# A change to a kernel

A Trainium2 kernel in raw Bass. Each change is traced through the code before it is run; then its result is given, and at the end why.

## The inputs

The reference program's inputs, by name, type and shape:

~~~text
L0_attn_x: float32 [2, 1024, 256]
L0_attn_W_K: float32 [16, 128, 256]
L0_attn_W_Q: float32 [16, 128, 256]
L0_attn_W_V: float32 [16, 128, 256]
L0_attn_W_O: float32 [256, 2048]
L0_ffn_router_weight: float32 [32, 256]
L0_ffn_e_score_correction_bias: float32 [32]
L0_ffn_gate_proj: float32 [32, 128, 256]
L0_ffn_up_proj: float32 [32, 128, 256]
L0_ffn_down_proj: float32 [32, 256, 128]
L0_ffn_shared_gate: float32 [256, 256]
L0_ffn_shared_up: float32 [256, 256]
L0_ffn_shared_down: float32 [256, 256]
~~~

## The kernel

This version passes the check below. Parts that the changes do not touch are left out, as marked.

~~~python
import concourse.bass as bass
import numpy as np
from concourse import mybir
from contextlib import ExitStack
F32 = mybir.dt.float32
F32R = mybir.dt.float32r
BF16 = mybir.dt.bfloat16
ALU = mybir.AluOpType
ACT = mybir.ActivationFunctionType
AX = mybir.AxisListType
P = 128
B, S, D = 2, 1024, 256
H, DH = 16, 128
E, I, SI = 32, 128, 256
G, TOPG, TOPK = 8, 4, 8
SCALE = 2.5
EPS = 1e-5
MASKED = -1.0e30
NEVER = -3.0e38
ND = D // P
NT = S // P
NQ = 512
NC = S // NQ
BC = NQ // P
PAIRS = H // 2
EX = E + SI // I
PAIR = """
# ... lines 28 to 33 left out
START = """
# ... lines 35 to 37 left out
MIDDLE = """
# ... lines 39 to 44 left out
ROUTE = """
# ... lines 46 to 51 left out
LAST = """
# ... lines 53 to 57 left out
def items(order):
    return [(w[0], *(int(i) for i in w[1:].split(".")), *([0] * ("." not in w))) for w in order.split()]
PROJ = [(1, "q", 0), (1, "k", 0), (1, "q", 1), (1, "k", 1),
        (0, "q", 0), (0, "k", 0), (0, "q", 1), (0, "k", 1)] + [(None, "v", n) for n in range(NT // 2)]
NX = len(PROJ)
X_OWN = 4
ROWS = 2 * NT
TRS = 2 * (BC + NT)
BANKED = TRS + 2 * 2 * NC
NP = B * PAIRS
STATS, APPLY = 2 * BC + 1, BC + 4
TILES = 96
PT = TILES // 2
WORD = 16
BIG = 16384.0
RING, WC = 8, 6 * D
WH = WC // 2
GU = 2 * ND * I
PRE = 4
NS = B * NT
NTASK = NS + B * PT
TASKS = [("s", 0, NT), ("m", 0, PT), ("m", 1, PT), ("s", 1, NT)]
TAIL = 36
COMBINE = NT + PT + 6
YQ, GATHERS, FLYING = 4, 32, 4
def task(g):
    for what, b, n in TASKS:
        if g < n:
            return what, b, g
        g -= n
def is_rows(g):
    return NT <= g < NT + B * PT
def step_items(n):
    result = [("A", n + 2, 0)] * (n + 2 < NTASK) + [("C", n, 0)]
    return result + [("E", n + 4, 0)] * is_rows(n + 4) + [("B", n + 1, 0)] * (n + 1 < NTASK)
def after_attention():
# ... lines 94 to 98 left out
    for n in range(TAIL):
        step = step_items(n)
        for at in (1, 3) if n < 12 else (2,):
            if extra:
                step.insert(at, extra.pop(0))
        result += step
    assert not extra
    return result
def tail_items():
    result, late = [], [("F", 1, i) for i in range(NT * TOPK)]
    for n in range(TAIL, NTASK):
        result += step_items(n)
        if n >= COMBINE and 2 * (n - COMBINE) < NT * TOPK:
            result += [("F", 0, 2 * (n - COMBINE)), ("F", 0, 2 * (n - COMBINE) + 1)]
        if n >= NT + B * PT:
            result += late[:8]
            del late[:8]
    return result + late
def woven(order, extra):
    result = list(order)
    for n, item in reversed(list(enumerate(extra))):
        result.insert((n + 1) * len(order) // (len(extra) + 1), item)
    return result
START, PAIR, MIDDLE = items(START), items(PAIR), items(MIDDLE)
ROUTE, LAST = items(ROUTE), items(LAST) + after_attention()
SLOTS = woven(PAIR, [("G", 0, n) for n in range(10)] + [("K", 0, 0), ("Q", 0, 0)])
DISPATCH = woven(PAIR, [("K", 0, n) for n in range(1, 19)])
def flat(t):
    return t[:, :, :].rearrange("p a b -> p (a b)")
def walk(order):
    count = {"TW": 0, "V": 0, "XYLMQJZ": 0}
    for kind, k, n in order:
        group = next((g for g in count if kind in g), None)
        yield kind, k, n, count.get(group)
        if group:
            count[group] += 1
def count_of(order, what):
    return next(m for *item, m in walk(order) if tuple(item) == what)
def t_count(k, n):
    return [0, BC, BC + NT, 2 * BC + NT][k] + n
def uses(order):
    return sum(kind in "XYLMQJZ" for kind, _, _ in order)
def runs():
    result, x_before = [], uses(START)
    for first, end, order in [(0, PAIRS - 1, PAIR), (PAIRS - 1, PAIRS, MIDDLE), (PAIRS, PAIRS + 1, ROUTE),
                              (PAIRS + 1, PAIRS + 2, SLOTS), (PAIRS + 2, PAIRS + 3, DISPATCH),
                              (PAIRS + 3, NP - 1, PAIR),
                              (NP - 1, NP, LAST)]:
        result.append((first, end, order, x_before))
        x_before += (end - first) * uses(order)
    return result
RUNS = runs()
X_ROUTE, X_SLOTS, X_LAST = RUNS[2][3], RUNS[3][3], RUNS[-1][3]
def each_pair(engine, pair, unroll_from=NP):
    for first, end, order, x_before in RUNS:
        b = first // PAIRS
        if end - first == 1 or first >= unroll_from:
            for p in range(first, end):
                pair(b, p, order, (p - first) * NX + x_before)
        else:
            with engine.Fori(first, end) as p:
                pair(b, p, order, (p - first) * NX + x_before)
def norm_of(order, half):
    return half + B * NC if order in (ROUTE, LAST) else half
def gathered(i):
    return i % NT, i // NT
def scored(k):
    return ((k + 1) // 2) % 2, (k + 1) % 2, k == 3
def width(r):
    return P * (r + 1)
def layer(nc, x, w_a, w_b, w_o, router, bias, experts, out):
    with ExitStack() as ctx:
        build(nc, ctx, x, w_a, w_b, w_o, router, bias, experts, out)
def build(nc, ctx, x, w_a, w_b, w_o, router, bias, experts, out):
    def sb(name, shape, dt=F32, until=ctx):
        return until.enter_context(nc.sbuf_tensor(name, shape, dt))
    def sem(name):
        return ctx.enter_context(nc.semaphore("s_" + name))
    ws = nc.dram_tensor("ws", [EX, P, WC], F32, kind="Internal").ap()
    xs = [nc.dram_tensor(f"xs_{b}", [TILES * P, D], F32, kind="Internal").ap() for b in range(B)]
    ys = [nc.dram_tensor(f"ys_{b}", [TILES * P, D], F32, kind="Internal").ap() for b in range(B)]
# ... lines 180 to 209 left out
    chosen, seen = sb("chosen", [P, NT, E], BF16), sb("seen", [P, NT + 1, E], BF16)
    slots = [sb(f"slots{b}", [P, NT, TOPK], mybir.dt.int32) for b in range(B)]
    ck = [sb(f"ck{b}", [P, NT, TOPK]) for b in range(B)]
    tiles, base, end = sb("tiles", [P, E]), sb("base", [P, E]), sb("end", [P, E])
    number_int = sb("number_int", [1, TILES], mybir.dt.int32)[:, :]
    number, owner = sb("number", [1, TILES]), sb("owner", [1, TILES])
    need = sb("need", [1, TOPK], mybir.dt.int32)
    owners = [sb(f"owners{b}", [1, TILES // WORD], mybir.dt.int32) for b in range(B)]
    bit, gain = sb("bit", [1, TILES]), sb("gain", [1, TILES])
    bits = sb("bits", [1, TILES // WORD])
    ends = [sb(f"ends{b}", [1, E], mybir.dt.int32) for b in range(B)]
    expT_b1, counts_b1 = raw_a[0:E, :], raw_b[:, 0:(NT + 1) * E]
    worst_by, worst = raw_b[0:NT * TOPK, 288:288 + P], raw_b[0:NT * TOPK, 416:417]
    worst_row, worst_of = raw_b[0:1, 424:424 + NT * TOPK], raw_b[0:1, 488:488 + TOPK]
    with ExitStack() as attention:
        split_to = [sb(f"split_to{n}", [P, WC], F32R, attention) for n in range(2)]
        raw = [sb(f"raw{n}", [P, WH], F32, attention) for n in range(2)]
        prob = [sb(f"prob{c}", [P, BC, NQ * (c + 1)], F32, attention) for c in range(NC)]
        pT_hi = [sb(f"pT_hi{n}", [P, NQ], F32R, attention) for n in range(3)]
        pT_lo = [sb(f"pT_lo{n}", [P, NQ], F32R, attention) for n in range(3)]
        v_hi = [sb(f"v_hi{a}", [P, NT, DH], F32R, attention) for a in range(2)]
        v_lo = [sb(f"v_lo{a}", [P, NT, DH], F32R, attention) for a in range(2)]
        v_raw = sb("v_raw", [P, NT, DH], F32, attention)
        q_hi = [sb(f"q_hi{a}", [P, S], F32R, attention) for a in range(2)]
        q_lo = [sb(f"q_lo{a}", [P, S], F32R, attention) for a in range(2)]
        k_hi = [sb(f"k_hi{a}", [P, S], F32R, attention) for a in range(2)]
        k_lo = [sb(f"k_lo{a}", [P, S], F32R, attention) for a in range(2)]
    with ExitStack() as routing:
        room_b0 = [sb(f"room{n}", [P, S], F32, routing) for n in range(3)]
        counts_b0 = sb("counts", [P, (NT + 1) * E], F32, routing)
        expT_b0 = sb("expT", [E, S], F32, routing)
    ring_cols = sb("ring", [P, RING * WC], F32R)
    ring = [ring_cols[:, n * WC:(n + 1) * WC] for n in range(RING)]
    later = sb("later", [P, 10 * D])
    with ExitStack() as routing:
        room_b1 = [sb(f"late_room{n}", [P, S], F32, routing) for n in range(3)]
    yg = [sb(f"yg{n}", [P, D])[:, :] for n in range(GATHERS // 2)]
    yg += [t[:, d, n * D:(n + 1) * D].bitcast(F32) for t in (xT_hi, xT_lo) for d in range(ND) for n in range(S // D)]
    xq = [sb(f"xq{n}", [P, 4, D])[:, :, :] for n in range(2)]
    xs_hi, xs_lo = [[t[:, n * NQ:(n + 1) * NQ] for n in range(2)] for t in (a_hi, a_lo)]
    sg, h = [[sb(f"{w}{n}", [P, 2 * I])[:, :] for n in range(2)] for w in ("sg", "h")]
    hT_hi, hT_lo = [[sb(f"hT_{w}{n}", [P, 2 * I], F32R)[:, :] for n in range(2)] for w in ("hi", "lo")]
    yq = [sb(f"yq{n}", [P, 4 * D])[:, :] for n in range(YQ)]
    rooms = [[r[:, :] for r in room_b0], [r[:, :] for r in room_b1]]
# ... lines 254 to 257 left out
    ps_s = [ctx.enter_context(nc.psum_tensor(f"ps_s{n}", [P, S], F32)) for n in range(2)]
    ps_t = [ctx.enter_context(nc.psum_tensor(f"ps_t{n}", [P, NQ], F32)) for n in range(2)]
    ps_z = ctx.enter_context(nc.psum_tensor("ps_z", [P, NQ], F32))
    ps_x = ctx.enter_context(nc.psum_tensor("ps_x", [P, NQ], F32))
# ... lines 262 to 264 left out
    ps_y = [ps_t[1][:, :], ps_z[:, :]]
    s_const, s_load = sem("const"), [sem(f"load{n}") for n in range(B * NT // 2)]
    s_in, s_router = sem("in"), sem("router")
    s_raw_a, s_raw_b = sem("raw_a"), sem("raw_b")
# ... lines 269 to 275 left out
    s_pv = sem("pv")
# ... lines 277 to 279 left out
    s_route, s_seen, s_slots, s_tables = sem("route"), sem("seen"), sem("slots"), sem("tables")
    s_zeroed, s_xs = sem("zeroed"), [[sem("xs0")], [sem(f"xs1_{n}") for n in range(FLYING)]]
    s_raw, s_pre = [sem(f"raw{n}") for n in range(2)], sem("pre_split")
    s_ws = [sem(f"ws{n}") for n in range(2)]
    s_ring, s_w = [sem(f"ring{n}") for n in range(RING)], sem("weights")
    s_xq, s_xT, s_xs_hi, s_xs_lo = [sem(f"xq{n}") for n in range(2)], sem("xT"), sem("xs_hi"), sem("xs_lo")
    s_gu, s_silu, s_h = sem("gu"), sem("silu"), sem("h")
    s_hT, s_hT_hi, s_hT_lo = sem("hT"), sem("hT_hi"), sem("hT_lo")
    s_y, s_y_out, s_y_add = sem("y"), sem("y_out"), sem("y_add")
    s_ys = [sem(f"ys{n}") for n in range(YQ)]
    s_yg, s_acc = [sem(f"yg{n}") for n in range(GATHERS)], sem("acc")
# ... lines 291 to 294 left out
    CONSTS = 25 + WORD
    X_SCORES = [X0 + x_before + count_of(order, ("M", b, 0)) + 1
                for b, (order, x_before) in enumerate([(ROUTE, X_ROUTE), (LAST, X_LAST)])]
    X_RANKS = [X0 + x_before + count_of(order, ("Q", b, 0)) + 1
               for b, (order, x_before) in enumerate([(SLOTS, X_SLOTS), (LAST, X_LAST)])]
    X_NEED = X0 + X_LAST + count_of(LAST, ("Z", 1, 0)) + 1
    X_TOKENS = X0 + X_LAST + count_of(LAST, ("Y", 2 * NC - 1, ND - 1)) + 1
    def y_done(b, t):
        return 2 * NT + b * TILES + t
    block = ctx.enter_context(nc.Block())
    @block.sync
    def _(sp):
# ... lines 307 to 313 left out
        for n in range(2):
            sp.dma_start(raw[n][:, :], experts[n]).then_inc(s_raw[n], 16)
            sp.sem_inc(s_ws[n], WS0)
        sp.wait_ge(s_const, CONSTS)
        def store_split(e, p, k, last):
            sp.wait_ge(s_pre, p * PRE + k + 1)
            sp.dma_start(ws[e], split_to[k % 2][:, :].bitcast(F32)).then_inc(s_ws[k % 2], 16)
            if not last:
                sp.dma_start(raw[k % 2][:, :], experts[e + 2]).then_inc(s_raw[k % 2], 16)
        def pair(p, now, then, count):
            sp.wait_ge(s_a, 2 * (p + 1))
            if then is not None:
                sp.dma_start(raw_a[:, :], w_a[then]).then_inc(s_raw_a, 16)
            if count:
                store_split(p * PRE, p, 0, False)
            sp.wait_ge(s_o[1], p + O0)
            sp.dma_start(raw_o[:, 1, :], w_o[now * 2 + 1]).then_inc(s_raw_o[1], 16)
            for k in range(1, 3) if count else ():
                store_split(p * PRE + k, p, k, False)
            sp.wait_ge(s_b, p + 1)
            if then is not None:
                sp.dma_start(raw_b[:, :], w_b[then]).then_inc(s_raw_b, 16)
            sp.wait_ge(s_o[0], p + 1)
            if then is not None:
                sp.dma_start(raw_o[:, 0, :], w_o[then * 2]).then_inc(s_raw_o[0], 16)
            for k in range(3, count):
                store_split(p * PRE + k, p, k, count > PRE and k >= count - 2)
            if count:
                for rows in (*xs, ys[1]):
                    to = rows.rearrange("(i t p) d -> i p t d", i=PAIRS, p=P)[now]
                    sp.dma_start(to, flat(taken).unsqueeze(1).to_broadcast([P, TILES // PAIRS, D]))\
                        .then_inc(s_zeroed, 16)
        with sp.Fori(0, PAIRS - 1) as i:
            pair(i, i, i + 1, PRE)
        pair(PAIRS - 1, PAIRS - 1, 0, PRE + 2)
        with sp.Fori(0, PAIRS - 1) as i:
            pair(PAIRS + i, i, i + 1, 0)
        pair(NP - 1, PAIRS - 1, None, 0)
        def relay(idx):
            sp.wait_ge(s_ring[idx % RING], 16 * (idx // RING) + 16)
            sp.sem_inc(s_w, 1)
        def again(place):
            slot = (1 - place) % RING
            loads = sum(idx % RING == slot for idx in range(2 + E))
            sp.wait_ge(s_ring[slot], 16 * (loads + place // RING))
            sp.sem_inc(s_w, 1)
        def load(slot, which):
            sp.dma_start(ring[slot].bitcast(F32), ws[which]).then_inc(s_ring[slot], 16)
        def until_done(b, e):
            until = sp.value_load(ends[b][0:1, e:e + 1], min_val=0, max_val=TILES)
            sp.wait_ge(s_y, until + y_done(b, 0))
        for idx in range(2 + E):
            if idx == 0:
                sp.wait_ge(s_tables, 1)
            elif idx == 3:
                sp.wait_ge(s_pv, PV0 + NP * TRS)
            elif RING <= idx < RING + 2:
                sp.wait_ge(s_y, y_done(0, 0))
            elif idx >= RING + 2:
                until_done(0, idx - 2 - RING)
            load(idx % RING, E + idx if idx < 2 else idx - 2)
            if idx > 0:
                relay(idx - 1)
        relay(2 + E - 1)
        for place in range(RING, E):
            if place == RING:
                sp.wait_ge(s_tables, 2)
            until_done(1, E - 1 - (place - RING))
            load((1 - place) % RING, E - 1 - place)
            if place > RING:
                again(place - 1)
        for n in range(2):
            until_done(1, E - 1 - (E + n - RING))
            load((1 - E - n) % RING, E + n)
            again(E + n - 1)
        again(E + 1)
        for n in range(B * NT // 2):
            b, t = divmod(2 * n, NT)
            done = NT * TOPK - NT + t + 2
            sp.wait_ge(s_acc, b * NT * TOPK + done)
            sp.dma_start(out[b, t * P:(t + 2) * P, :].rearrange("(t p) d -> p t d", p=P),
                         acc[:, 2 * n:2 * n + 2, :]).then_inc(s_out[b], 16)
        for b in range(B):
            sp.wait_ge(s_out[b], 16 * NT // 2)
        for n in range(YQ):
            sp.wait_ge(s_ys[n], 16 * B * PT // 2 // YQ)
    @block.gpsimd
    def _(pool):
        pool.memset(ident[:, :], 0.0).then_inc(s_const, 1)
# ... lines 403 to 413 left out
        def split(hi, lo, src, count, done):
            pool.tensor_tensor(hi, src, zero[:, 0:1].to_broadcast([P, src.shape[-1]]),
                               ALU.add).then_inc(s_pool, 1)
            pool.wait_ge(s_pool, count + 1)
            pool.tensor_tensor(lo, src, hi.bitcast(F32), ALU.subtract).then_inc(done, 1)
        def power(q):
            pool.wait_ge(s_stats, (q + 1) * STATS)
            pool.tensor_tensor(inv[:, q % 2, :], var[:, q % 2, :],
                               neg_half[:, 0:1].to_broadcast([P, BC]), ALU.pow).then_inc(s_pow, 1)
        def split_a(count):
            for part in range(2):
                at = slice(part * 512, (part + 1) * 512)
                split(a_hi[:, at], a_lo[:, at], raw_a[:, at], count + part, s_a)
        power(0)
        power(1)
# ... lines 429 to 461 left out
        def split_v1(p, count, x_before):
            pool.wait_ge(s_x_free, x_before + X0)
            pool.wait_ge(s_pv, PV0 + p * TRS)
            split(flat(v_hi[1]), flat(v_lo[1]), flat(v_raw), count, s_v1)
        def split_o1(p, count):
            pool.wait_ge(s_raw_o[1], 16 * p + 16)
            pool.wait_ge(s_bank, p * BANKED + 1)
            split(o_hi[1][:, :], o_lo[1][:, :], raw_o[:, 1, :], count, s_o[1])
        def pre_split(p, k, count):
            pool.wait_ge(s_raw[k % 2], 16 * (PRE // 2 * p + k // 2) + 16)
            pool.wait_ge(s_ws[k % 2], 16 * (PRE // 2 * p + k // 2) + WS0)
            split(split_to[k % 2][:, 0:WH], split_to[k % 2][:, WH:], raw[k % 2][:, :], count, s_pre)
        def scatter(b, i):
            t, k = divmod(i, TOPK)
            pool.indirect_dma_start(
                xs[b], bass.IndirectOffsetOnAxis(ap=slots[b][:, t, k:k + 1], axis=0),
                xn[:, t, :], None).then_inc(s_xs[b][i % len(s_xs[b])], 16)
        def paced_scatters(p, values, done):
            for n, v in enumerate(values):
                pool.wait_ge(s_pv, PV0 + p * TRS + v)
                scatter(0, (p - PAIRS - 3) * 16 + done + n)
        def pair(b, p, order, x_before):
            early = b == 0
            n = (6 + PRE) * p + 5 if early else 6 * p + 5 + PRE * PAIRS + 2
            if order is not LAST:
                pool.wait_ge(s_raw_a, 16 * p + 32)
                pool.wait_ge(s_x, x_before)
                split_a(n)
                n += 2
                if order is MIDDLE:
                    power(2)
                    power(3)
                elif order is ROUTE:
                    power(4)
                    power(5)
                if early:
                    pre_split(p, 0, n)
                    n += 1
            split_v1(p, n, x_before)
            split_o1(p, n + 1)
            n += 2
            if early:
                for k in range(1, 3):
                    pre_split(p, k, n)
                    n += 1
            if order is LAST:
                return
            dispatching = not early and p >= PAIRS + 3
            if dispatching:
                if p == PAIRS + 3:
                    pool.wait_ge(s_slots, 1)
                    pool.wait_ge(s_zeroed, 16 * (B + 1) * PAIRS)
                paced_scatters(p, range(1, 4), 0)
            pool.wait_ge(s_raw_b, 16 * p + 32)
            pool.wait_ge(s_x, x_before + count_of(order, ("X", X_OWN - 1, 0)) + 1)
            split(b_hi[:, :], b_lo[:, :], raw_b[:, :], n, s_b)
            if dispatching:
                paced_scatters(p, range(5, 13), 3)
            pool.wait_ge(s_raw_o[0], 16 * p + 32)
            pool.wait_ge(s_pv, PV0 + p * TRS + t_count(2, 0) + 1)
            split(o_hi[0][:, :], o_lo[0][:, :], raw_o[:, 0, :], n + 1, s_o[0])
            n += 2
            if dispatching:
                paced_scatters(p, range(14, 19), 11)
            if early:
                for k in range(3, PRE + 2 * (order is MIDDLE)):
                    pre_split(p, k, n)
                    n += 1
# ... lines 530 to 532 left out
        def gather(b, i):
            t, k = gathered(i)
            n = (b * NT * TOPK + i) % GATHERS
            pool.indirect_dma_start(
                yg[n], None, ys[b],
                bass.IndirectOffsetOnAxis(ap=slots[b][:, t, k:k + 1], axis=0)).then_inc(s_yg[n], 16)
        pool.wait_ge(s_slots, 2)
        for i in range(NT * TOPK):
# ... lines 541 to 543 left out
        for n in range(YQ):
            pool.wait_ge(s_ys[n], 16 * PT // 2 // YQ)
        for i in range(NT * TOPK):
            if i >= GATHERS:
# ... lines 548 to 550 left out
        for k in range(TOPK):
            quad = pool.value_load(need[0:1, k:k + 1], min_val=0, max_val=TILES * P - 1) >> 9
            for n in range(YQ):
                pool.wait_ge(s_ys[n], (((quad + (YQ - n)) >> 2) + PT // 2 // YQ) * 16)
            pool.sem_inc(s_need, 1)
            for t in range(NT):
# ... lines 557 to 560 left out
    def _(pe):
        pe.sem_inc(s_pv, PV0)
        pe.wait_ge(s_const, 8)
        def three(to, w_hi, w_lo, m_hi, m_lo, start, stop):
            pe.matmul(to, w_hi, m_hi, start=start, stop=False)
            pe.matmul(to, w_hi, m_lo, start=False, stop=False)
            return pe.matmul(to, w_lo, m_hi, start=False, stop=stop)
        def transpose_xn(q, d, bank):
            for t in range(BC):
                pe.wait_ge(s_apply, (q + 1) * APPLY - BC + t + 1)
                last = pe.transpose(bank[:, t * P:(t + 1) * P],
                                    xn[:, q % NC * BC + t, d * P:(d + 1) * P], ident[:, :])
            last.then_inc(s_x, 1)
        def project(b, n, bank, weights):
            a, what, part = PROJ[n]
            if a == 1:
                pe.wait_ge(s_b, weights)
                w_hi, w_lo = b_hi, b_lo
            else:
                pe.wait_ge(s_a, weights)
                w_hi, w_lo = a_hi, a_lo
            if what == "v":
                for j in range(2):
                    t = b * S + (2 * part + j) * P
# ... lines 585 to 589 left out
            else:
                at = 0 if what == "q" else ND * DH
                t = b * S + part * NQ
                for d in range(ND):
                    w = slice(at + d * DH, at + (d + 1) * DH)
                    last = three(bank[:, :], w_hi[:, w], w_lo[:, w], xT_hi[:, d, t:t + NQ],
                                 xT_lo[:, d, t:t + NQ], d == 0, d == ND - 1)
            last.then_inc(s_x, 1)
        def scores(a, r, row, x_need):
# ... lines 599 to 602 left out
            for k0 in range(0, width(r), NQ):
                k1 = max(min(width(r), k0 + NQ), k0 + 2 * P)
                diagonal = k0 <= r * P < k1
                last = three(to[:, k0:k1], q_hi[a][:, q], q_lo[a][:, q], k_hi[a][:, k0:k1],
                             k_lo[a][:, k0:k1], True, not diagonal)
                if diagonal:
                    last = pe.matmul(to[:, r * P:(r + 1) * P], ident_bf[:, :], causal[:, :],
                                     start=False, stop=True)
            last.then_inc(s_scores, 1)
        def transpose(c, n, bank, use, rows):
            pe.wait_ge(s_bank_free, use + BANK0 - 1)
            pe.wait_ge(s_exp, rows + EXP0)
            for j in range(max(n - c * BC, 0), BC):
                last = pe.transpose(bank[:, j * P:(j + 1) * P], prob[c][:, j, n * P:(n + 1) * P],
                                    ident[:, :])
            last.then_inc(s_bank, 1)
        def times_v(a, c, n, t, t_use):
            pe.wait_ge(s_bank_free, t_use + BANK0 + 1)
            diag = max(n - c * BC, 0)
            if diag == BC - 1:
                m_hi, m_lo, q0 = pL_hi[:, :], pL_lo[:, :], (BC - 2) * P
            else:
                q0 = diag * P
                m_hi, m_lo = pT_hi[t % 3][:, q0:], pT_lo[t % 3][:, q0:]
            three(ps_z[:, q0:], v_hi[a][:, n, :], v_lo[a][:, n, :], m_hi, m_lo, n == 0,
                  n == (c + 1) * BC - 1).then_inc(s_pv, 1)
        def project_out(a, n, bank, use, chunk, weights):
            pe.wait_ge(s_bank_free, use + BANK0 - 1)
            pe.wait_ge(s_z_lo, chunk)
            pe.wait_ge(s_o[a], weights)
            for j in range(2):
                q = slice((2 * n + j) * P, (2 * n + j + 1) * P)
                last = three(bank[:, j * D:(j + 1) * D], z_hi[:, q], z_lo[:, q],
                             o_hi[a][:, :], o_lo[a][:, :], True, True)
            last.then_inc(s_bank, 1)
# ... lines 638 to 654 left out
        def logits(b, c, to):
            at = slice(b * S + c * NQ, b * S + (c + 1) * NQ)
            for d in range(ND):
                last = three(to[0:E, :], rw_hi[:, d, :], rw_lo[:, d, :], xT_hi[:, d, at],
                             xT_lo[:, d, at], d == 0, d == ND - 1)
            last.then_inc(s_x, 1)
        def transpose_scores(to, b):
            for t in range(NT):
                last = pe.transpose(to[:, t * E:(t + 1) * E], expT[b][:, t * P:(t + 1) * P],
                                    ident[0:E, 0:E])
            last.then_inc(s_x, 1)
        def count_ranks(b):
            pe.wait_ge(s_seen, b + 1)
            pe.matmul(ps_x[:, 0:NT * E], ones[:, :], seen[:, 0:NT, :].rearrange("p t e -> p (t e)"),
                      start=True, stop=False)
            pe.matmul(ps_x[:, 0:NT * E], tri[:, :], flat(chosen), start=False, stop=True)
            pe.matmul(ps_x[:, NT * E:(NT + 1) * E], ones[:, :], seen[:, NT, :],
                      start=True, stop=True).then_inc(s_x, 1)
        def turn(to, t, rows):
            pe.transpose(to, t, ident[0:rows, 0:rows]).then_inc(s_x, 1)
        weights, at_tile = {}, {}
        def expert(b, j):
            w, n = divmod(j, WORD)
            if n == 0:
                word = pe.value_load(owners[b][0:1, w:w + 1], min_val=0, max_val=2 ** (WORD + 4) - 1)
                at_tile["word"], at_tile["expert"] = word, pe.snap(word & (E - 1))
            else:
                more = (at_tile["word"] >> (4 + n)) & 1
                at_tile["expert"] = pe.snap(at_tile["expert"] + more, min_val=0, max_val=E - 1)
            return at_tile["expert"]
        def gate_up(g):
            what, b, i = task(g)
            if g < 2:
                pe.wait_ge(s_exp, NP * ROWS + EXP0 - 1 + g)
            else:
                pe.wait_ge(s_h, g - 1)
            if what == "s":
                if i == 0:
                    pe.wait_ge(s_w, 2 if b == 0 else 2 + E + E - RING + 2)
                if i == 0 and b == 1:
                    pe.wait_ge(s_x_free, X_TOKENS)
                weights[g] = ring[0:2] if b == 0 else [ring[1], ring[0]]
                at = slice(b * S + i * P, b * S + (i + 1) * P)
                rows = [[(xT_hi[:, d, at], xT_lo[:, d, at]) for d in range(ND)]] * 2
            else:
                if i == 0:
                    pe.wait_ge(s_tables, b + 1)
                first, second = expert(b, 2 * i), expert(b, 2 * i + 1)
                at = [(e + 2 if b == 0 else e * (RING - 1) + E + 1) & (RING - 1) for e in (first, second)]
                weights[g] = [ring_cols[:, bass.ds(a * WC, WC)] for a in at]
                pe.wait_ge(s_w, second + (3 if b == 0 else 3 + E - RING))
                pe.wait_ge(s_xs_lo, g - NT + 1)
                cuts = [[slice((j * ND + d) * P, (j * ND + d + 1) * P) for d in range(ND)] for j in range(2)]
                rows = [[(xs_hi[g % 2][:, c], xs_lo[g % 2][:, c]) for c in cut] for cut in cuts]
            for j in range(2):
                hi, lo = [weights[g][j][:, at:at + GU].rearrange("p (m d i) -> p d m i", m=2, d=ND)
                          for at in (0, WH)]
                to = ps_gu[g % 2][:, j * 2 * I:(j + 1) * 2 * I].rearrange("p (m i) -> p m i", m=2)
                for d in range(ND):
                    last = three(to, *rows[j][d], hi[:, d], lo[:, d], d == 0, d == ND - 1)
            last.then_inc(s_gu, 1)
        def transpose_rows(g):
            _, b, i = task(g)
            u = g - NT
            pe.wait_ge(s_xq[u // 2 % 2], 16 * (u // 4) + 16)
            if u >= 2:
                pe.wait_ge(s_xs_lo, u - 1)
            for j in range(2):
                for d in range(ND):
                    at = (j * ND + d) * P
                    last = pe.transpose(ps_xT[u % 2][:, at:at + P],
                                        xq[u // 2 % 2][:, u % 2 * 2 + j, d * P:(d + 1) * P], ident[:, :])
            last.then_inc(s_xT, 1)
        def transpose_h(g):
            if g == 0:
                pe.wait_ge(s_bank_free, BANK0 + NP * BANKED)
            else:
                pe.wait_ge(s_hT_lo, g)
            pe.wait_ge(s_h, g + 1)
            for j in range(2):
                last = pe.transpose(ps_hT[:, j * I:(j + 1) * I], h[g % 2][:, j * I:(j + 1) * I], ident[:, :])
            last.then_inc(s_hT, 1)
        def y_free(g):
            if g < 2:
                return
            what, b, i = task(g - 2)
            if what == "s":
                pe.wait_ge(s_y_add, b * NT + i + 1)
            else:
                pe.wait_ge(s_y_out, b * PT + i + 1)
        def down(g):
            what, _, _ = task(g)
            pe.wait_ge(s_hT_lo, g + 1)
            y_free(g)
            if g == 0:
                pe.wait_ge(s_bank_free, BANK0 + NP * BANKED)
            elif g == 1:
                pe.wait_ge(s_z_lo, NP * 4)
            for j in range(2):
                at = slice(j * I, (j + 1) * I)
                w = weights[g][j]
                hi, lo = w[:, GU:WH], w[:, WH + GU:]
                to = ps_y[g % 2][:, 0:D] if what == "s" else ps_y[g % 2][:, j * D:(j + 1) * D]
                last = three(to, hT_hi[g % 2][:, at], hT_lo[g % 2][:, at], hi, lo,
                             what == "m" or j == 0, what == "m" or j == 1)
                if what == "m":
                    last.then_inc(s_y, 1)
            if what == "s":
                last.then_inc(s_y, 2)
            del weights[g]
        def moe(kind, g):
            if kind == "A":
                gate_up(g)
            elif kind == "B":
                transpose_h(g)
            elif kind == "C":
                down(g)
            elif kind == "E":
                transpose_rows(g)
# ... lines 774 to 787 left out
        def pair(b, p, order, x_before):
            then = 1 if order is MIDDLE else b
            for kind, k, n, m in walk(order):
                if kind in "XYLMQJZ":
                    pe.wait_ge(s_x_free, x_before + m + X0)
                if kind == "X":
                    own = k < X_OWN
                    project(b if own else then, k, ps_x,
                            p + 1 if own else 2 * (p + 1) + (1 if k < X_OWN + 4 else 2))
                elif kind == "Y":
                    transpose_xn(norm_of(order, k), n, ps_x)
                elif kind == "L":
                    logits(k, n, ps_x)
                elif kind == "M":
                    transpose_scores(ps_x, k)
                elif kind == "Q":
                    count_ranks(k)
                elif kind == "J":
                    pe.wait_ge(s_slots, k + 1)
                    turn(ps_x[0:NT * TOPK, 0:P], best[:, :, :].rearrange("p t k -> p (t k)"), P)
                elif kind == "Z":
                    turn(ps_x[0:1, 0:NT * TOPK], worst, NT * TOPK)
                elif kind in "ABCE":
                    moe(kind, k)
                else:
                    attend(kind, k, n, m, p, order, x_before)
# ... lines 814 to 817 left out
    def _(act):
# ... lines 819 to 822 left out
        def xn_high(half, d, bank, use):
            act.wait_ge(s_x, use + 1)
            act.activation(xT_hi[:, d, half * NQ:(half + 1) * NQ], bank[:, :],
                           ACT.Copy).then_inc(s_x_hi, 1)
        def project(n, bank, use):
            a, what, part = PROJ[n]
            act.wait_ge(s_x, use + 1)
            if what == "v":
                src = bank[:, :].rearrange("p (t a h) -> p a t h", t=2, a=2)
                t = slice(2 * part, 2 * part + 2)
                act.activation(v_raw[:, t, :], src[:, 1], ACT.Copy)
                act.activation(v_hi[0][:, t, :], src[:, 0], ACT.Copy).then_inc(s_x_hi, 1)
            elif what == "q":
                act.activation(q_hi[a][:, part * NQ:(part + 1) * NQ], bank[:, :], ACT.Copy,
                               scale=DH ** -0.5).then_inc(s_x_hi, 1)
# ... lines 838 to 840 left out
        def exponentials(r, row):
            act.wait_ge(s_max, row + 1)
            c, j = r // BC, r % BC
            act.activation(prob[c][:, j, 0:width(r)], ps_s[r % 2][:, 0:width(r)], ACT.Exp,
                           bias=neg_max[:, r:r + 1],
                           accum_out=row_sum[:, c, j:j + 1]).then_inc(s_exp, 1)
# ... lines 847 to 862 left out
        def load_rows(q):
            b, i = divmod(q, PT // 2)
            if i == 0:
                for signal in s_xs[b]:
                    act.wait_ge(signal, 16 * NT * TOPK // len(s_xs[b]))
            act.dma_start(xq[q % 2], xs[b][i * NQ:(i + 1) * NQ, :].rearrange("(t p) d -> p t d", p=P))\
                .then_inc(s_xq[q % 2], 16)
        def store_rows(q):
            b, i = divmod(q, PT // 2)
            act.wait_ge(s_y_out, 2 * q + 2)
            act.dma_start(ys[b][i * NQ:(i + 1) * NQ, :].rearrange("(t p) d -> p t d", p=P),
                          yq[q % YQ].rearrange("p (t d) -> p t d", d=D)).then_inc(s_ys[q % YQ], 16)
        def moe(kind, g):
# ... lines 876 to 892 left out
            elif kind == "C" and what == "m":
# ... lines 894 to 897 left out
                act.activation(yq[q % YQ][:, u % 2 * NQ:(u % 2 + 1) * NQ], ps_y[g % 2],
                               ACT.Copy).then_inc(s_y_out, 1)
            elif kind == "E":
                act.wait_ge(s_xT, u + 1)
# ... lines 902 to 913 left out
        def pair(_, p, order, x_before):
            for kind, k, n, m in walk(order):
                if kind == "X":
                    project(k, ps_x, x_before + m)
                elif kind == "Y":
                    xn_high(k, n, ps_x, x_before + m)
                elif kind == "L":
                    act.wait_ge(s_x, x_before + m + 1)
                    act.activation(expT[k][:, n * NQ:(n + 1) * NQ], ps_x[0:E, :], ACT.Exp,
                                   scale=-1.0).then_inc(s_x_hi, 1)
                elif kind == "M":
                    act.wait_ge(s_x, x_before + m + 1)
                    act.activation(flat(score), ps_x[:, 0:NT * E], ACT.Copy).then_inc(s_x_hi, 1)
                elif kind == "Q":
                    act.wait_ge(s_x, x_before + m + 1)
                    act.activation(counts[k], ps_x[:, 0:(NT + 1) * E], ACT.Copy).then_inc(s_x_hi, 1)
                elif kind == "J":
                    act.wait_ge(s_x, x_before + m + 1)
                    act.activation(worst_by, ps_x[0:NT * TOPK, 0:P], ACT.Copy).then_inc(s_x_hi, 1)
                elif kind == "Z":
                    act.wait_ge(s_x, x_before + m + 1)
                    act.activation(worst_row, ps_x[0:1, 0:NT * TOPK], ACT.Copy).then_inc(s_x_hi, 1)
                elif kind in "ABCE":
                    moe(kind, k)
                elif kind in "RTVW":
                    attend(kind, k, n, m, p)
# ... lines 940 to 944 left out
    def _(dve):
# ... lines 946 to 981 left out
        def xn_low(half, d, bank, use):
            at = slice(half * NQ, (half + 1) * NQ)
            dve.wait_ge(s_x_hi, use + 1)
            dve.tensor_tensor(xT_lo[:, d, at], bank[:, :], xT_hi[:, d, at].bitcast(F32),
                              ALU.subtract).then_inc(s_x_free, 1)
# ... lines 987 to 1003 left out
        def maximum(r, row):
            dve.wait_ge(s_scores, row + 1)
            dve.tensor_reduce(neg_max[:, r:r + 1], ps_s[r % 2][:, 0:width(r)], AX.X, ALU.max,
                              negate=True).then_inc(s_max, 1)
# ... lines 1008 to 1038 left out
        def step(*instructions):
            nonlocal routed
            for instruction in instructions:
                instruction.then_inc(s_route, 1)
            routed += len(instructions)
        def ready():
            dve.wait_ge(s_route, routed)
# ... lines 1046 to 1184 left out
        def last_write(b, t, signal, count):
            if (b, t) in written:
                dve.wait_ge(*written[b, t])
            written[b, t] = signal, count
        def moe(kind, g):
            what, b, i = task(g)
            u = g - NT
            if kind == "A":
# ... lines 1193 to 1196 left out
                dve.tensor_tensor(by[0], by[1],
                                  ps_gu[g % 2].rearrange("p (j m i) -> p j m i", j=2, m=2)[:, :, 1],
                                  ALU.mult).then_inc(s_h, 1)
            elif kind == "B":
                dve.wait_ge(s_hT_hi, g + 1)
                dve.tensor_tensor(hT_lo[g % 2], ps_hT, hT_hi[g % 2].bitcast(F32),
                                  ALU.subtract).then_inc(s_hT_lo, 1)
            elif kind == "C" and what == "s":
                if g == 0:
# ... lines 1206 to 1208 left out
                to = acc[:, b * NT + i, :]
                dve.tensor_tensor(to, ps_y[g % 2][:, 0:D], to, ALU.add).then_inc(s_y_add, 1)
            elif kind == "E":
                dve.wait_ge(s_xs_hi, u + 1)
                dve.tensor_tensor(xs_lo[g % 2], ps_xT[u % 2], xs_hi[g % 2].bitcast(F32),
                                  ALU.subtract).then_inc(s_xs_lo, 1)
        def combine(b, i):
            t, k = gathered(i)
            at = b * NT * TOPK + i
            dve.wait_ge(s_yg[at % GATHERS], 16 * (at // GATHERS) + 16)
            last_write(b, t, s_acc, at + 1)
            to = acc[:, b * NT + t, :]
            dve.scalar_tensor_tensor(to, yg[at % GATHERS], ck[b][:, t, k:k + 1], to,
                                     ALU.mult, ALU.add).then_inc(s_acc, 1)
# ... lines 1223 to 1234 left out
        def pair(b, p, order, x_before):
            for kind, k, n, m in walk(order):
                if kind == "N":
                    if n == 0 and order is LAST and k >= NC:
                        use = count_of(order, ("W", k, 1)) + 1
                        dve.wait_ge(s_bank_free, BANK0 + p * BANKED + use)
                    if n == 2 and order is LAST and k == NC:
                        dve.wait_ge(s_xs[0][0], 16 * NT * TOPK)
                    norm(norm_of(order, k), n)
                elif kind == "X":
                    project(k, ps_x, x_before + m)
                elif kind == "Y":
                    xn_low(k, n, ps_x, x_before + m)
                elif kind == "L":
                    dve.wait_ge(s_x_hi, x_before + m + 1)
                    part = expT[k][:, n * NQ:(n + 1) * NQ]
                    dve.tensor_scalar(part, part, 1.0, None, ALU.add).then_inc(s_x_free, 1)
                elif kind == "M":
                    dve.wait_ge(s_x_hi, x_before + m + 1)
                    dve.reciprocal(flat(score), flat(score)).then_inc(s_x_free, 1)
                elif kind == "G":
                    route(k, n)
                elif kind == "K":
                    dispatch(k, n)
                elif kind == "Q":
                    dve.wait_ge(s_x_hi, x_before + m + 1)
                    dve.tensor_tensor(rooms[k][0][:, 0:E * NT].rearrange("p (e j) -> p e j", j=NT),
                                      counts[k][:, NT * E:].unsqueeze(2).to_broadcast([P, E, NT]),
                                      thr[:, :].unsqueeze(1).to_broadcast([P, E, NT]),
                                      ALU.is_gt).then_inc(s_x_free, 1)
                elif kind == "J":
                    dve.wait_ge(s_x_hi, x_before + m + 1)
                    dve.tensor_reduce(worst, worst_by, AX.X, ALU.min).then_inc(s_x_free, 1)
                elif kind == "Z":
                    dve.wait_ge(s_x_hi, x_before + m + 1)
                    step(dve.tensor_reduce(worst_of, worst_row.rearrange("p (t k) -> p k t", k=TOPK),
                                           AX.X, ALU.min))
                    ready()
                    dve.tensor_scalar(need[:, :], worst_of, -1.0, BIG,
                                      ALU.mult, ALU.add).then_inc(s_x_free, 1)
                elif kind in "ABCE":
                    moe(kind, k)
                else:
                    attend(kind, k, n, m, b, p)
# ... lines 1279 to 1284 left out
def kernel(**inputs):
    import concourse.bacc as bacc
    from concourse.bass_utils import run_bass_kernel_spmd
    def by_chunk(w):
        w = np.swapaxes(w, -1, -2)
        w = w.reshape(*w.shape[:-2], ND, P, w.shape[-1])
        return np.swapaxes(w, -3, -2)
    a = {k: np.asarray(v) for k, v in inputs.items()}
    wq, wk, wv = (by_chunk(a["L0_attn_W_" + n]) for n in "QKV")
    first = [w[0::2].reshape(PAIRS, P, ND * DH) for w in (wq, wk)]
    second = [w[1::2].reshape(PAIRS, P, ND * DH) for w in (wq, wk)]
    v2 = wv.reshape(PAIRS, 2, P, ND, DH).transpose(0, 2, 3, 1, 4).reshape(PAIRS, P, ND * 2 * DH)
    wo = a["L0_attn_W_O"].reshape(D, H, DH).transpose(1, 2, 0)
    def shared(w):
        return w.reshape(SI // I, I, D)
# ... lines 1300 to 1315 left out
    args = [nc.dram_tensor(k, v.shape, mybir.dt.from_np(v.dtype), kind="ExternalInput").ap()
            for k, v in arrays.items()]
    out = nc.dram_tensor("out_dram", (B, S, D), F32, kind="ExternalOutput").ap()
# ... lines 1319 to 1322 left out
~~~

## The check

Each version is built for the chip and then run in the instruction-level simulator with its race detector on. The run must end, and the outputs must be finite and agree with the reference within bounds. A version can fail by a data race, a semaphore race, a deadlock, NaN or inf, wrong values, a read of memory that it has not written, or a refusal by the build. The simulator fills memory that was never written with NaN and refuses most reads of bytes that still belong to an earlier tile. The race detector takes semaphore waits and drains, with what follows from them, as order. Queue order serves between TensorE's matmuls and transposes, except in the row-tile case below; on another engine it does not order a compute instruction's write after an earlier compute instruction's read, whatever the distance. It also counts as data races, when nothing orders them, two engines on one PSUM bank and 32-partition quadrant, reads included; two matmuls from different row tiles of one tiling mode into one bank and quadrant; and two Pool instructions in which different Q7 cores both read or both write the same 16 partitions, the cores being counted from each operand's start partition. A wait on an engine's compute instruction covers its earlier compute instructions. Most reads of SBUF or PSUM bytes last written under another tensor's name are refused, padding included.

## Change 1, to the kernel above

~~~diff
--- before.py
+++ after.py
@@ -222,11 +222,11 @@
     worst_by, worst = raw_b[0:NT * TOPK, 288:288 + P], raw_b[0:NT * TOPK, 416:417]
     worst_row, worst_of = raw_b[0:1, 424:424 + NT * TOPK], raw_b[0:1, 488:488 + TOPK]
     with ExitStack() as attention:
-        split_to = [sb(f"split_to{n}", [P, WC], F32R, attention) for n in range(2)]
-        raw = [sb(f"raw{n}", [P, WH], F32, attention) for n in range(2)]
         prob = [sb(f"prob{c}", [P, BC, NQ * (c + 1)], F32, attention) for c in range(NC)]
         pT_hi = [sb(f"pT_hi{n}", [P, NQ], F32R, attention) for n in range(3)]
         pT_lo = [sb(f"pT_lo{n}", [P, NQ], F32R, attention) for n in range(3)]
+        split_to = [sb(f"split_to{n}", [P, WC], F32R, attention) for n in range(2)]
+        raw = [sb(f"raw{n}", [P, WH], F32, attention) for n in range(2)]
         v_hi = [sb(f"v_hi{a}", [P, NT, DH], F32R, attention) for a in range(2)]
         v_lo = [sb(f"v_lo{a}", [P, NT, DH], F32R, attention) for a in range(2)]
         v_raw = sb("v_raw", [P, NT, DH], F32, attention)
@@ -235,6 +235,7 @@
         k_hi = [sb(f"k_hi{a}", [P, S], F32R, attention) for a in range(2)]
         k_lo = [sb(f"k_lo{a}", [P, S], F32R, attention) for a in range(2)]
     with ExitStack() as routing:
+        sb("below_split", [P, 3 * S + 6 * NQ], F32, routing)
         room_b0 = [sb(f"room{n}", [P, S], F32, routing) for n in range(3)]
         counts_b0 = sb("counts", [P, (NT + 1) * E], F32, routing)
         expT_b0 = sb("expT", [E, S], F32, routing)
@@ -350,11 +351,11 @@
             pair(PAIRS + i, i, i + 1, 0)
         pair(NP - 1, PAIRS - 1, None, 0)
         def relay(idx):
-            sp.wait_ge(s_ring[idx % RING], 16 * (idx // RING) + 16)
+            sp.wait_ge(s_ring[(idx - 2) % RING], 16 * (idx // RING) + 16)
             sp.sem_inc(s_w, 1)
         def again(place):
-            slot = (1 - place) % RING
-            loads = sum(idx % RING == slot for idx in range(2 + E))
+            slot = (-1 - place) % RING
+            loads = sum((idx - 2) % RING == slot for idx in range(2 + E))
             sp.wait_ge(s_ring[slot], 16 * (loads + place // RING))
             sp.sem_inc(s_w, 1)
         def load(slot, which):
@@ -365,13 +366,13 @@
         for idx in range(2 + E):
             if idx == 0:
                 sp.wait_ge(s_tables, 1)
-            elif idx == 3:
+            elif idx == 2:
                 sp.wait_ge(s_pv, PV0 + NP * TRS)
             elif RING <= idx < RING + 2:
                 sp.wait_ge(s_y, y_done(0, 0))
             elif idx >= RING + 2:
                 until_done(0, idx - 2 - RING)
-            load(idx % RING, E + idx if idx < 2 else idx - 2)
+            load((idx - 2) % RING, E + idx if idx < 2 else idx - 2)
             if idx > 0:
                 relay(idx - 1)
         relay(2 + E - 1)
@@ -379,12 +380,12 @@
             if place == RING:
                 sp.wait_ge(s_tables, 2)
             until_done(1, E - 1 - (place - RING))
-            load((1 - place) % RING, E - 1 - place)
+            load((-1 - place) % RING, E - 1 - place)
             if place > RING:
                 again(place - 1)
         for n in range(2):
             until_done(1, E - 1 - (E + n - RING))
-            load((1 - E - n) % RING, E + n)
+            load((-1 - E - n) % RING, E + n)
             again(E + n - 1)
         again(E + 1)
         for n in range(B * NT // 2):
@@ -679,29 +680,29 @@
                 word = pe.value_load(owners[b][0:1, w:w + 1], min_val=0, max_val=2 ** (WORD + 4) - 1)
                 at_tile["word"], at_tile["expert"] = word, pe.snap(word & (E - 1))
             else:
-                more = (at_tile["word"] >> (4 + n)) & 1
-                at_tile["expert"] = pe.snap(at_tile["expert"] + more, min_val=0, max_val=E - 1)
+                at_tile["expert"] = pe.snap(at_tile["expert"] + (at_tile["growth"] & 1), min_val=0,
+                                            max_val=E - 1)
+            at_tile["growth"] = at_tile["word"] >> (5 + n)
             return at_tile["expert"]
         def gate_up(g):
             what, b, i = task(g)
             if g < 2:
                 pe.wait_ge(s_exp, NP * ROWS + EXP0 - 1 + g)
-            else:
-                pe.wait_ge(s_h, g - 1)
             if what == "s":
                 if i == 0:
                     pe.wait_ge(s_w, 2 if b == 0 else 2 + E + E - RING + 2)
                 if i == 0 and b == 1:
                     pe.wait_ge(s_x_free, X_TOKENS)
-                weights[g] = ring[0:2] if b == 0 else [ring[1], ring[0]]
+                weights[g] = ring[RING - 2:] if b == 0 else [ring[RING - 1], ring[RING - 2]]
                 at = slice(b * S + i * P, b * S + (i + 1) * P)
                 rows = [[(xT_hi[:, d, at], xT_lo[:, d, at]) for d in range(ND)]] * 2
             else:
                 if i == 0:
                     pe.wait_ge(s_tables, b + 1)
                 first, second = expert(b, 2 * i), expert(b, 2 * i + 1)
-                at = [(e + 2 if b == 0 else e * (RING - 1) + E + 1) & (RING - 1) for e in (first, second)]
-                weights[g] = [ring_cols[:, bass.ds(a * WC, WC)] for a in at]
+                at = [(e & (RING - 1)) * WC if b == 0 else (e & (RING - 1)) * -WC + (RING - 1) * WC
+                      for e in (first, second)]
+                weights[g] = [ring_cols[:, bass.ds(a, WC)] for a in at]
                 pe.wait_ge(s_w, second + (3 if b == 0 else 3 + E - RING))
                 pe.wait_ge(s_xs_lo, g - NT + 1)
                 cuts = [[slice((j * ND + d) * P, (j * ND + d + 1) * P) for d in range(ND)] for j in range(2)]
@@ -716,9 +717,8 @@
         def transpose_rows(g):
             _, b, i = task(g)
             u = g - NT
-            pe.wait_ge(s_xq[u // 2 % 2], 16 * (u // 4) + 16)
-            if u >= 2:
-                pe.wait_ge(s_xs_lo, u - 1)
+            if u % 2 == 0:
+                pe.wait_ge(s_xq[u // 2 % 2], 16 * (u // 4) + 16)
             for j in range(2):
                 for d in range(ND):
                     at = (j * ND + d) * P
@@ -728,24 +728,13 @@
         def transpose_h(g):
             if g == 0:
                 pe.wait_ge(s_bank_free, BANK0 + NP * BANKED)
-            else:
-                pe.wait_ge(s_hT_lo, g)
             pe.wait_ge(s_h, g + 1)
             for j in range(2):
                 last = pe.transpose(ps_hT[:, j * I:(j + 1) * I], h[g % 2][:, j * I:(j + 1) * I], ident[:, :])
             last.then_inc(s_hT, 1)
-        def y_free(g):
-            if g < 2:
-                return
-            what, b, i = task(g - 2)
-            if what == "s":
-                pe.wait_ge(s_y_add, b * NT + i + 1)
-            else:
-                pe.wait_ge(s_y_out, b * PT + i + 1)
         def down(g):
             what, _, _ = task(g)
             pe.wait_ge(s_hT_lo, g + 1)
-            y_free(g)
             if g == 0:
                 pe.wait_ge(s_bank_free, BANK0 + NP * BANKED)
             elif g == 1:
~~~

### Trace

1. The hunks in order.
 - `split_to` and `raw` move behind `prob`, `pT_hi` and `pT_lo` in the attention region.
 - A filler `below_split` of `3 * S + 6 * NQ` columns precedes `room_b0`, `counts_b0` and `expT_b0`.
 - `relay` and `again` use ring slots rotated by two (`s_ring`).
 - The load loop waits for `s_pv` at idx 2 instead of 3, and its slot is `(idx - 2) % RING`.
 - The descending loads use `(-1 - place) % RING`.
 - `expert` keeps a `growth` expression.
 - `gate_up` drops the `s_h` wait and gets new slot formulas.
 - `transpose_rows` drops the `s_xs_lo` wait and the odd `s_xq` wait.
 - `transpose_h` drops the `s_hT_lo` wait. `y_free` goes (`s_y_add`, `s_y_out`).

2. Attention region in bytes per partition from its base A. `prob` is 4\*512\*4 = 8192 plus 4\*1024\*4 = 16384, so 0 to 24576. The six `pT` buffers are 2048 each: `pT_hi` 24576 to 30720, `pT_lo` 30720 to 36864. `split_to` is 2 x 6144: 36864 to 43008 and 43008 to 49152. `raw` is 2 x 3072, ending at 55296. The total is the same as before, so space is not in question.

3. Routing region, which starts again at A once the attention stack has closed. `below_split` has 3072 + 3072 = 6144 columns, 24576 bytes. `room_b0` is 3 x 4096: 24576 to 36864. `counts_b0` is 9\*32\*4 = 1152: 36864 to 38016. `expT_b0` is 4096: 38016 to 42112. Question: is the filler meant to end at `split_to`? That would need `prob` (6144 columns) plus `pT` (3072), 9216 columns. The filler covers `prob` alone. So the rooms lie exactly on the six `pT` buffers, and `counts_b0` and `expT_b0` lie in `split_to[0]`. In the old order, the rooms lay on `split_to` and `expT_b0` on `raw` (12288+1152 = 13440 to 17536).

4. Is `expT_b0` on `split_to[0]` ordered? Its writer is ACT at kind L in ROUTE, pair 8: `act.wait_ge(s_x, x_before + m + 1)`, then `expT[k][:, n * NQ:(n + 1) * NQ]`. The last user of `split_to[0]` is the store of k = 4 in pair 7: `sp.dma_start(ws[e], split_to[k % 2][:, :].bitcast(F32)).then_inc(s_ws[k % 2], 16)`. MIDDLE runs `pre_split` to k = 5. Pool's wait for k = 4, `16 * (PRE // 2 * p + k // 2) + WS0` = 16\*16 + WS0, covers the stores before that one. The k = 4 store itself is number 17 on that semaphore, and no later printed `pre_split` waits for it. The printed L path has PE waiting on `s_x_free` and ACT on `s_x`; neither follows `s_ws`. The Trainium skill's DMA page says that a DMA's data is ordered through its completion semaphore. So an ACT write meets a DMA read, and the lines quoted here show no order between them. The dispatch code may wait for `s_ws` before `s_tables`, but its first item, K 0 0, belongs to pair 9, after L. Some setup lines of ACT, and route, are left out.

5. Are the rooms on `pT` ordered? SLOTS is pair 9, `woven(PAIR, ...)`, so attention for batch 1 runs around the item Q. There DVE writes `rooms[k][0][:, 0:E * NT]`, 256 columns, which is the first half of `pT_hi[0]`. PE reads `pT_hi[t % 3][:, q0:]` in `times_v` throughout the same pair. The three `pT` buffers hold blocks ahead of their product. The room contents also have to last into K items 1 to 18 of DISPATCH, a pair later, while every third transposed block is written to `pT_hi[0]`. Either accesses collide, or a read meets bytes last written as the other tensor. The writers in attend and the readers in dispatch are left out, so the exact first pair there stays open, but both owners are live together.

6. Ring, batch 0. idx 0 and 1 go to slots 6 and 7, matching `ring[RING - 2:]`. idx 2 is expert 0 in slot 0. idx 8 reloads slot 6 after `y_done(0, 0)` = 16, which is eight shared tasks at two increments. idx 10 is expert 8 in slot 0 after expert 0. idx 33 is expert 31 in slot 7. `relay` expects 16\*(idx//8)+16: slot 0 is loaded at idx 2, 10, 18, 26 with idx//8 = 0 to 3, and slot 6 at 0, 8, 16, 24, 32 with 0 to 4. The counts agree.

7. Ring, batch 1. Place p uses slot 7 - p%8. Places 0 to 7 are experts 31 to 24, already resident at slots 7 to 0. `(e & (RING - 1)) * -WC + (RING - 1) * WC` gives the same slot. Place 8 goes to slot 7, with loads = 5 (idx 1, 9, 17, 25, 33), so the wait is 16\*6. Place 33 goes to slot 6, wait 16\*(5+4). The shared slots are 7 then 6, as in `[ring[RING - 1], ring[RING - 2]]`. Closed.

8. Early loads. Slots 6 and 7 cover 36864 to 49152, the `split_to` bytes, so they do avoid `prob` and `pT`. Slot 0 is on `prob`, and the `s_pv` wait moved to idx 2 guards it. The ring rotation is sound.

9. `growth`. After n = 0 it is word >> 5, and n = 1 takes bit 5, formerly `>> (4 + 1)`. After n = 14 it is word >> 19, and n = 15 takes bit 19. Same bits.

10. Removed PE waits, with step order A(n+2), C(n), E(n+4), B(n+1). `gate_up(g)` in step g-2 follows B(g-2) in step g-3, which waits `s_h` >= g-1. `transpose_h(g)` follows C(g-1) in its own step, which waits `s_hT_lo` >= g. `transpose_rows(10)` is in step 6 after A(8), which waits `s_xs_lo` >= 1, exactly u-1; the last, g = 103, is in step 99 after A(101), which waits 94 = u-1. The odd `s_xq` wait has the same value as the even one before it. These close; the prelude in after_attention is left out.

11. `y_free`. For shared tasks, DVE's add for C(g-2) precedes its B(g), whose `s_hT_lo` increment `down(g)` awaits. For expert tasks, DVE's B(g) waits `s_hT_hi` >= g+1. If ACT raises that in B(g), it follows ACT's copy of C(g-2), and the chain reaches PE. The ACT line is in the left-out part of moe. Nothing printed speaks against it.

12. Weighing. The rotation and the dropped waits hold on the printed lines. The filler is 12288 bytes short. The first consequence met is pair 8's ACT write of `expT_b0` against the unfinished or unawaited store DMA from `split_to[0]`; next come the rooms on live `pT` buffers in pair 9. A refused read under another name is the rival form, and comes later. The forecast is a data race.

Verdict before the run: it fails with a data race (chance of passing: 5 in 100).

### Result

The version failed with a data race.

~~~text
RaceCondition: Single-core race (core 0)
WRITE(room1) without proper synchronization with prior op READ(pT_hi2) which is PE instruction #3660, but this WRITE is only synchronized with PE instructions through #3653.
Prior Instruction I-5069 :  PE Matmult out=[dt.float32@ps_z_set:[[512, 128], [1, 512]]] in=[dt.float32r@pT_hi2_set:[[512, 128], [1, 512]], dt.float32r@v_lo0_set+128:[[1024, 128], [1, 128]]] start_tensor_calc=False stop_tensor_calc=False tile_size=(128, 128) tile_position=(0, 0)  update:S[s_pv]++1
Current Instruction I-22621 : DVE TensorTensor wait:S[s_zeroed]>=384 out=[dt.float32@room1_set:[[1024, 128], [1, 512]]] in=[dt.float32@group_set:[[64, 128], [8, 8], [0, 8], [1, 8]], dt.float32@group_set:[[64, 128], [1, 64], [0, 8]]] op=AluOpType.is_gt  update:S[s_route]++1
~~~

## Why change 1 failed

Another version passed the same check. Against the failing version:

~~~diff
--- before.py
+++ after.py
@@ -235,7 +235,7 @@
         k_hi = [sb(f"k_hi{a}", [P, S], F32R, attention) for a in range(2)]
         k_lo = [sb(f"k_lo{a}", [P, S], F32R, attention) for a in range(2)]
     with ExitStack() as routing:
-        sb("below_split", [P, 3 * S + 6 * NQ], F32, routing)
+        sb("below_split", [P, 6 * S + 6 * NQ], F32, routing)
         room_b0 = [sb(f"room{n}", [P, S], F32, routing) for n in range(3)]
         counts_b0 = sb("counts", [P, (NT + 1) * E], F32, routing)
         expT_b0 = sb("expT", [E, S], F32, routing)
@@ -367,13 +367,14 @@
             if idx == 0:
                 sp.wait_ge(s_tables, 1)
             elif idx == 2:
+                relay(1)
                 sp.wait_ge(s_pv, PV0 + NP * TRS)
             elif RING <= idx < RING + 2:
                 sp.wait_ge(s_y, y_done(0, 0))
             elif idx >= RING + 2:
                 until_done(0, idx - 2 - RING)
             load((idx - 2) % RING, E + idx if idx < 2 else idx - 2)
-            if idx > 0:
+            if idx not in (0, 2):
                 relay(idx - 1)
         relay(2 + E - 1)
         for place in range(RING, E):
~~~

The filler `sb("below_split", [P, 3 * S + 6 * NQ], F32, routing)` is 3072 + 3072 = 6144 columns, just the size of `prob` (2048 + 4096). Routing storage restarts at the attention base, so the three rooms (3072 columns) land on the six `pT` buffers (6 x 512). `room1` starts 1024 columns in, exactly at `pT_hi2`, and its first 512 columns are that buffer. Batch 0's routing on DVE writes them (`is_gt`, updating `s_route`) while attention still feeds matmuls with `m_hi, m_lo = pT_hi[t % 3][:, q0:], pT_lo[t % 3][:, q0:]`. DVE is synchronized with PE only through #3653; the read is #3660.

The deciding rule, from the message and the check: a write needs semaphore order after an earlier read on another engine. In the first kernel the rooms lay on `split_to`, which PE does not read.

Hunk 1 makes the filler 6144 + 3072 = 9216 columns, `prob` plus `pT`, so the rooms return to `split_to` and the overlap is gone: a cure. A chip could be harmed: the overview page of the Trainium skill calls unsynchronized access to the same memory a real hazard, and live probabilities could be overwritten.

The trace in hindsight. Step 3 decided it: the filler is 12288 bytes short and the rooms lie on the `pT` buffers. Step 12 is false in "The first consequence met is pair 8's ACT write of `expT_b0`": the reported pair is DVE's write of `room1` against PE's read of `pT_hi2`. Step 5 had the right owners, but named the item Q and `pT_hi[0]`; the writer reported updates `s_route`, likely a route item. It rested on left-out lines. Step 4's store of `split_to[0]` was not reported, though ACT's write in pair 8 came before the reported one; the passing version puts `expT_b0` on `raw` instead. Step 8 called the moved wait safe without checking that `relay(1)`, which gives the `s_w` of 2 that `gate_up` needs, now follows the `s_pv` wait; whether that deadlocks depends on left-out LAST, not run.

To carry over. When aliased SBUF buffers are reordered behind a filler, add up the columns of everything now placed below the intended target and check which live buffer each alias lands on, and which engine still reads it.
